# A change to a kernel

A Trainium2 kernel in raw Bass. Each change is traced through the code before it is run; then its result is given, and at the end why.

## The inputs

The reference program's inputs, by name, type and shape:

~~~text
L0_attn_a_hidden_states: float32 [8, 1024, 128]
L0_attn_a_conv_w: float32 [128, 4]
L0_attn_a_Wq: float32 [128, 64]
L0_attn_a_Wk: float32 [128, 64]
L0_attn_a_Wv: float32 [128, 128]
L0_attn_a_Wb: float32 [128, 4]
L0_attn_a_Wg: float32 [128, 128]
L0_attn_a_norm_w: float32 [32]
L0_attn_a_Wo: float32 [128, 128]
L0_attn_b_W_rkv: float32 [128, 384]
L0_attn_b_b_rkv: float32 [384]
L0_attn_b_W_o: float32 [128, 128]
L0_attn_b_b_o: float32 [128]
L0_attn_b_nu_log: float32 [128]
L0_attn_b_gamma_log: float32 [128]
L0_ffn_router_w: float32 [8, 128]
L0_ffn_w_fc: float32 [8, 128, 512]
L0_ffn_b_fc: float32 [8, 512]
L0_ffn_w_proj: float32 [8, 512, 128]
L0_ffn_b_proj: float32 [8, 128]
~~~

## The kernel

This version passes the check below. Parts that the changes do not touch are left out, as marked.

~~~python
from contextlib import ExitStack
import concourse.bass as bass
from concourse import mybir
F32 = mybir.dt.float32
F32R = mybir.dt.float32r
U32 = mybir.dt.uint32
ALU = mybir.AluOpType
ACT = mybir.ActivationFunctionType
AXX = mybir.AxisListType.X
P = 128
D = 128
HEADS = 4
DK = 16
DKP = 32
DV = 32
RH = DV + DK
C = 32
# ... lines 18 to 23 left out
def bc(ap, axis, n):
    v = ap.unsqueeze(axis)
    shape = list(v.shape)
    shape[axis] = n
    return v.to_broadcast(shape)
class Chain:
    def __init__(self, eng, sem):
        self.eng, self.sem, self.base, self.k = eng, sem, 0, 0
    def mark(self, ins):
        ins.then_inc(self.sem, 1)
        self.k += 1
        return self.k
    def link(self, ins):
        self.mark(ins)
        self.wait()
    def wait(self, k=None):
        self.eng.wait_ge(self.sem, self.base + (self.k if k is None else k))
    def enter(self, i, per):
        self.done, self.per, self.k = self.base + self.k, per, 0
        self.base = i * per + self.done
    def leave(self, n):
        assert self.k == self.per, f"{self.k} links in the body, {self.per} stated"
        self.base, self.k = self.done + n * self.per, 0
def hybrid_kernel(nc, ap, out, phases=4):
    assert phases == 4
    B, L, _ = ap["hidden"].shape
    NB = B * L // P
    BPB = L // P
    E, _, HID = ap["w_fc"].shape
    HC = HID // P
    GB = 4
    GT = GB * P
    HB = GB // 2
    HT = HB * P
    N_HALVES = (2 * B * L - E) // HT + E
    N_FULL = (N_HALVES - E) // 2
# ... lines 60 to 65 stand in the diff
    ROW = D + 2 * E
    TO = D + E
    IR = 8
    OR = 4
    WB = 4 * HID + 2 * E
    BF, BP, OH = 4 * HID, 4 * HID + HC, 4 * HID + E
    XB = 4
    GPB = BPB // GB
    assert GPB == 2 and B == 2 * Q and L == B * P
    CG = BPB // 2
    NCK = L // C
# ... lines 77 to 80 left out
    with ctx:
        delta_ctx = ExitStack()
        def sb(name, shape, dt=F32):
            return ctx.enter_context(nc.sbuf_tensor(name, [P] + shape, dt))
# ... lines 85 to 96 left out
        iota8 = sb("iota8", [E])
        ids = sb("ids", [NB])
        first = sb("first", [E])
        restart = sb("restart", [E, BPB])
        steps = sb("steps", [NST])
        tiles = sb("tiles", [NT])
        filler = sb("filler", [ROW])
        ones_row = sb("ones_row", [P])
# ... lines 105 to 118 left out
        before = sb("before", [P])
# ... lines 120 to 143 left out
        run = sb("run", [2, E, BPB])
# ... lines 145 to 147 left out
        slot_u = sb("slot_u", [2, 2, BPB], U32)
# ... lines 149 to 184 left out
        oT = sb1("oT", [GT])
        def flat(v):
            return v.rearrange("p s t -> p (s t)")
        def diagonal_blocks(t, i, what):
            start, dims = {
                "ml": (0, [[C, i], [1, i]]),
                "row": (C * i, [[1, i]]),
                "row out": (i, [[C, i]]),
            }[what]
            return bass.AP(tensor=t[:, :, :].tensor, offset=t[:, :, :].offset + start,
                           ap=[list(t[:, :, :].ap[0]), [SUB * C + SUB, 2]] + dims)
        delta_ctx.close()
        n_e = sb("n_e", [E])
        over = sb("over", [E, NST])
        pairs = sb("pairs", [E])
        took_to = sb("took_to", [E])
        took = sb("took", [E])
        halves = sb("halves", [E])
# ... lines 203 to 208 stand in the diff
        row0 = sb("row0", [E])
        in_e = sb("in_e", [NT, E])
        in_f = sb("in_f", [NT, E])
        tab = sb("tab", [2, NT])
        tab_u = sb("tab_u", [2, NT], U32)
        end_u = sb("end_u", [E], U32)
        hidf = sb("hidf", [2, HC, GT])
        lin_ctx = ExitStack()
        lin = lin_ctx.enter_context(nc.sbuf_tensor("lin", [P, 4, L], F32))
        l_yT, l_r0, l_r1, l_x = (lin[:, k, :] for k in range(4))
# ... lines 219 to 222 left out
        rs1 = lin_ctx.enter_context(nc.sbuf_tensor("rs1", [P, 2 * L], F32))
        l_oT = lin_ctx.enter_context(nc.sbuf_tensor("l_oT", [P, 2, GT], F32))
        lin_ctx.close()
        fin_ctx = ExitStack()
        fin = fin_ctx.enter_context(nc.sbuf_tensor("fin", [P, B - 1, 2 * L], F32))
        fin_ctx.close()
        wb = sb("wb", [XB, WB], F32R)
        xt = sb("xt", [XB, GB, ROW])
        yTh = sb("yTh", [2, GT], F32R)
        yTl = sb("yTl", [2, GT], F32R)
        hidh = sb("hidh", [2, HC, GT], F32R)
        hidl = sb("hidl", [2, HC, GT], F32R)
        out_t = sb("out_t", [2, GT])
# ... lines 236 to 238 left out
        idt = sb("idt", [IR, GB], U32)
# ... lines 240 to 250 left out
        xs = nc.dram_tensor("xs", [SPARE + GT, ROW], F32, kind="Internal").ap()
        res = [nc.dram_tensor(f"res{m}", [2 * B * L, D], F32, kind="Internal").ap() for m in range(2)]
        SEMS = {}
        def s(name):
            if name not in SEMS:
                SEMS[name] = sem(name)
            return SEMS[name]
# ... lines 258 to 291 left out
        R_VAR = 10
# ... lines 293 to 301 left out
        R_SEND = (25, 23, 32, 33)
        SLOTS = 42
        BK_O, BK_P, BK_B, BK_A = 4, 5, 6, 7
        def route_banks(g):
            return (BK_P,) * 4 if g < B else (0, 0, 1, 1)
        WS0, QS0, KV0 = 0, 2 * DV, 0
# ... lines 308 to 313 stand in the diff
        N_PREP = 2 * E
# ... lines 315 to 321 stand in the diff
            if k in short_at:
                column.append(N_FULL + short_at[k])
            else:
                column.append(fulls)
                fulls += 1
        def blocks_of(t):
            return GB if column[t % NT] < N_FULL else HB
        def puts(t, p):
            return sum(blocks_of(k) for k in range(t) if k % OR == p)
        def prep_in(sp, k):
            e, kind = divmod(k, 2)
            if k >= 1:
                sp.wait_ge(s("p_lo"), k)
            src = ap["w_proj"][e].rearrange("(c p) n -> p c n", p=P) if kind else ap["w_fc"][e]
            dst = raw[:, :].rearrange("p (c n) -> p c n", c=HC) if kind else raw[:, :]
            sp.dma_start(dst, src).then_inc(s("p_in"), 16)
        @block.sync
        def _(sp):
            def load_groups(k):
                g0, g1 = LOADS[k]
                for r in range(2):
                    for j in range(Q):
                        src = ap["hidden"][Q * r + j, g0 * P:g1 * P, :].rearrange("(c t) d -> t c d", t=C)
                        sp.dma_start(x_rows(j, g0, g1, r), src).then_inc(s(f"x_in{k}"), 16)
# ... lines 346 to 355 left out
            with nc.allow_non_contiguous_dma(reason="a few hundred 4-byte elements, once"):
                for dst, src in loads:
                    sp.dma_start(dst, src).then_inc(s("w_in"), 16)
            for k in range(1, len(LOADS)):
                sp.wait_ge(s(f"x_in{k - 1}"), 16 * B)
                load_groups(k)
            prep_in(sp, 0)
            for k in range(N_PREP):
                e, kind = divmod(k, 2)
                sp.wait_ge(s("p_lo"), k + 1)
                sp.dma_start(wblob[e, :, kind * 2 * HID:(kind + 1) * 2 * HID],
                             hl[:, :, :].rearrange("p z f -> p (z f)").bitcast(F32)).then_inc(s("p_out"), 16)
                if k + 1 < N_PREP:
                    prep_in(sp, k + 1)
            sp.wait_ge(s("setup_sb"), 1)
            with nc.allow_non_contiguous_dma(reason="64 bytes a partition and expert, once"):
                sp.dma_start(wblob.rearrange("e p w -> p e w")[:, :, 4 * HID:WB], cst[:, :, :]).then_inc(s("p_cst"), 16)
            sp.wait_ge(s("fillers"), 1)
            sp.dma_start(xs[SPARE:SPARE + GT, :].rearrange("(p j) c -> p j c", j=GB), bc(filler[:, :], 1, GB)).then_inc(s("spare"), 16)
# ... lines 375 to 408 stand in the diff
                    sp.dma_start(xt[:, b, 0:nb], xs[bass.ds(row, nb * P), :].rearrange("(p j) c -> p j c", j=nb))\
                        .then_inc(sm(f"x{b}"), 16)
                    if t >= t0 + ahead:
                        weights(t)
            def results_sync(m):
                for p in range(OR):
                    sp.wait_ge(s(f"moe_put{p}"), 16 * puts((m + 1) * NT, p))
                for b in range(m * B, (m + 1) * B):
                    at, landed, _ = results_at(b)
                    if 2 <= b < B:
                        sp.wait_ge(s("r_took"), b - 1)
                    for k in range(2):
                        by_row = res[m][k * B * L:(k + 1) * B * L, :].rearrange("(p n) c -> p n c", p=P)
                        sp.dma_start(rs[at][:, k], by_row[:, b % B * BPB:(b % B + 1) * BPB, :]).then_inc(s(landed), 16)
# ... lines 423 to 426 left out
            sp.wait_ge(s("stored"), 16 * B * (B // 2))
        @block.gpsimd
        def _(pool):
# ... lines 430 to 433 left out
            pool.memset(ones_row[:, :], 1.0)
# ... lines 435 to 437 left out
            pool.affine_select(out=ident[:, :], in_=ident[:, :], compare_op=ALU.not_equal, fill=1.0,
                               base=0, pattern=[[-1, P]], channel_multiplier=1)
            t_diag = t_p[:, :, :]
            pool.affine_select(out=t_diag, in_=t_diag, compare_op=ALU.not_equal, fill=1.0,
                               base=0, pattern=[[1, C], [-1, C]], channel_multiplier=0)
            pool.iota(iota8[:, :], pattern=[[1, E]], base=0, channel_multiplier=0,
                      allow_small_or_imprecise_dtypes=True)
            pool.iota(first[:, :], pattern=[[CAP, E]], base=0, channel_multiplier=0,
                      allow_small_or_imprecise_dtypes=True)
            pool.iota(steps[:, :], pattern=[[HT, NST]], base=0, channel_multiplier=0,
                      allow_small_or_imprecise_dtypes=True)
            pool.iota(tiles[:, 0:N_FULL], pattern=[[1, N_FULL]], base=0, channel_multiplier=0,
                      allow_small_or_imprecise_dtypes=True)
            pool.iota(tiles[:, N_FULL:NT], pattern=[[1, N_SHORT]], base=0, channel_multiplier=0,
                      allow_small_or_imprecise_dtypes=True)
            pool.iota(ids[:, :], pattern=[[1, NB]], base=0, channel_multiplier=NB, allow_small_or_imprecise_dtypes=True)
# ... lines 454 to 456 left out
            ch.link(pool.memset(filler[:, :], 0.0))
            pool.affine_select(out=before[:, :], in_=before[:, :], compare_op=ALU.is_ge, fill=0.0,
                               base=-1, pattern=[[1, P]], channel_multiplier=-1)
            pool.memset(restart[:, :, 0:1], 0.0)
            pool.iota(filler[:, TO:TO + E], pattern=[[0, E]], base=2 * B * L, channel_multiplier=0,
                      allow_small_or_imprecise_dtypes=True)
            ch.link(pool.affine_select(out=cst[:, :, E:2 * E], in_=cst[:, :, E:2 * E], compare_op=ALU.not_equal, fill=1.0,
                                       base=0, pattern=[[1, E], [-1, E]], channel_multiplier=0))
            ch.eng.sem_inc(s("fillers"), 1)
            for q in range(Q):
                r = slice(C * q, C * q + C)
                ins = pool.affine_select(out=m_p[r, :], in_=m_p[r, :], compare_op=ALU.is_ge, fill=0.0,
                                         base=0, pattern=[[1, C]], channel_multiplier=-1)
# ... lines 470 to 523 left out
            def moe_pool(m):
                def sm(name):
                    return s(f"moe_{name}")
                for t in range(m * NT, (m + 1) * NT):
                    pool.wait_ge(sm("row"), t + 1)
                    for j in range(blocks_of(t)):
                        pool.indirect_dma_start(
                            res[m][:, :], bass.IndirectOffsetOnAxis(idt[:, t % IR, j:j + 1], 0),
                            orow[:, t % OR, j, :], None, bounds_check=2 * B * L - 1, oob_is_err=False).then_inc(sm(f"put{t % OR}"), 16)
# ... lines 533 to 549 left out
        def _(ve):
# ... lines 551 to 553 left out
            def variances(n0, nb, var_sem, y_sem, y_at, stats=stats, mv=mv, rstd=rstd, shift=shift):
# ... lines 555 to 563 left out
                ve.tensor_scalar(rstd[:, 0:nb], mv[:, 0:nb, 1], LN_EPS, None, ALU.add).then_inc(s(var_sem), 1)
# ... lines 565 to 574 left out
            def stage_a(g, t):
# ... lines 576 to 584 left out
                for k, (dst, c0, h0) in enumerate(((kn[:, g % 3], 0, 0), (qn[:, :, :], KW, HEADS))):
                    if t == A_KN + k:
                        ve.wait_ge(s("d_rn"), g + 1)
                        ve.tensor_tensor(dst.rearrange("p n (h d) -> p n h d", d=DK),
                                         kqv[:, :, c0:c0 + KW].rearrange("p n (h d) -> p n h d", d=DK),
                                         bc(rn[:, :, h0:h0 + HEADS], 3, DK), ALU.mult).then_inc(s("d_kn"), 1)
# ... lines 591 to 602 left out
                if t == A_RK:
                    ve.wait_ge(s("d_kn"), 2 * g + 1)
                    ve.tensor_tensor(R[:, g % 2, :, :, DV:RH], kn[:, g % 3].rearrange("p n (h d) -> p n h d", d=DK),
                                     bc(beta[:, :, :], 3, DK), ALU.mult).then_inc(s("d_R"), 1)
                if t in A_GRAM:
                    c = A_GRAM.index(t)
                    ve.wait_ge(s("d_gram"), g * CG + c + 1)
                    both = slice(2 * c, 2 * c + 2)
# ... lines 611 to 613 left out
                    ve.tensor_tensor(gp[:, g % 3, both].rearrange("p n (a h) t -> p (n a) h t", h=2), grams[:, :, :, 1],
                                     bc(bc(m_p[:, :], 1, 2), 1, 4), ALU.mult).then_inc(s("d_gp"), 1)
            def row_of_inverse(g, t, step):
# ... lines 617 to 620 left out
                if 1 <= i < C and step == 0:
                    if i == 1:
                        ve.wait_ge(s("d_np"), g + 1)
                    else:
                        ch.wait(marks["row"])
# ... lines 626 to 639 left out
            def stage_b(g, t):
                if t == B_TC:
                    ch.wait(marks["row"])
# ... lines 643 to 646 left out
            def stage_c(g, t):
                for c in range(CG):
                    k = t - C_AT[c]
                    at = g * CG + c
                    both = slice(2 * c, 2 * c + 2)
                    def by_pair(v):
                        return v.rearrange("p n (a d) -> p (n a) d", d=2 * DV)
                    if k == C_V:
                        ve.wait_ge(s("d_ws"), at + 1)
                        ve.wait_ge(s("d_uw"), at + 1)
                        ve.tensor_tensor(by_pair(vp[:, at % 2]), by_pair(u[:, g % 2, both]), ps[:, 0:4, WS0:WS0 + 2 * DV],
                                         ALU.subtract).then_inc(s("d_vp"), 1)
                    if k == C_S and at + 1 < NCK:
                        ve.wait_ge(s("d_kv"), at + 1)
                        for h in range(2):
                            cols = slice(DV * h, DV * h + DV)
# ... lines 663 to 671 left out
            def post(g, half, t):
# ... lines 673 to 675 left out
                if t == P_SS[half]:
                    ve.wait_ge(s("d_osq"), g * GPB + half + 1)
                    ch.link(ve.tensor_reduce(ro[:, half], osq[:, :, :].rearrange("p n (h d) -> p (n h) d", d=DV),
                                             AXX, ALU.add))
                    ve.tensor_scalar(ro[:, half], ro[:, half], 1.0 / DV, RMS_EPS, ALU.mult, ALU.add)\
                        .then_inc(s("d_oss"), 1)
                if t == P_GATE[half]:
                    marks["gs"] = ch.mark(ve.tensor_tensor(gs4, gs4, o4, ALU.mult))
                if t == P_O[half]:
                    ch.wait(marks["gs"])
                    ve.wait_ge(s("d_ro"), g * GPB + half + 1)
                    ve.tensor_tensor(o4.rearrange("p n (h d) -> p (n h) d", d=DV),
                                     gs4.rearrange("p n (h d) -> p (n h) d", d=DV),
                                     bc(ro[:, half], 2, DV), ALU.mult).then_inc(s("d_og"), 1)
                if t == P_X[half]:
                    ve.wait_ge(s("d_out"), g * GPB + half + 1)
                    xg = x[:, g * BPB + half * GB:g * BPB + (half + 1) * GB, :]
                    ve.tensor_tensor(xg, xg, ps[:, BK_P, :].rearrange("p (n c) -> p n c", n=GB), ALU.add)\
                        .then_inc(s("d_x"), 1)
            def route_variances(g):
                if g >= B:
                    ve.wait_ge(s("l_x"), (g - B + 2) * GPB)
                variances(g % B * BPB, BPB, "moe_var", "moe_y", g * BPB, r_stats, r_mv, r_rstd, r_shift)
            def choose(g):
# ... lines 700 to 706 left out
                k = ch.mark(ins)
                ve.tensor_tensor(dlt[:, :], top[:, :, 1], top[:, :, 0], ALU.subtract).then_inc(s("moe_dlt"), 1)
                ch.wait(k)
                ch.link(ve.tensor_copy(idxf[:, :, :], idx[:, :, 0:2]))
                for k in range(2):
                    ins = ve.tensor_tensor(oh[:, k], bc(iota8[:, :], 1, BPB), bc(idxf[:, :, k], 2, E), ALU.is_equal)
                ch.link(ins)
                ve.tensor_tensor(hit[:, :, :], oh[:, 0], oh[:, 1], ALU.add).then_inc(s("moe_hit"), 1)
            def weigh(g):
# ... lines 716 to 720 left out
                for k in range(2):
                    ins = ve.tensor_tensor(ohw[:, k], oh[:, k], bc(w12[:, k, :], 2, E), ALU.mult)
                ch.link(ins)
                ch.mark(ve.tensor_tensor(ysc[:, g % 2, :, D:D + E], ohw[:, 0], ohw[:, 1], ALU.add))
                ch.mark(ve.scalar_tensor_tensor(ysc[:, g % 2, :, TO:TO + E], oh[:, 1], float(B * L),
                                                bc(ids[:, g % B * BPB:(g % B + 1) * BPB], 2, E), ALU.mult, ALU.add))
            def place(g):
# ... lines 728 to 730 left out
                base = first[:, :] if g % B == 0 else run[:, 1 - g % 2, :, BPB - 1]
                ch.link(ve.tensor_tensor(tot[:, :, 0], tot[:, :, 0], base, ALU.add))
                ch.link(ve.tensor_tensor_scan(run[:, g % 2].rearrange("p e n -> p (e n)"),
                                              restart[:, :, :].rearrange("p e n -> p (e n)"),
                                              tot[:, :, :].rearrange("p e n -> p (e n)"), 0.0, ALU.mult, ALU.add))
                ch.link(ve.tensor_tensor(pos[:, :, :], run[:, g % 2], total, ALU.subtract))
                ch.link(ve.tensor_tensor(pos[:, :, :], pos[:, :, :],
                                         ps[:, route_banks(g)[3], 0:BPB * E].rearrange("p (n e) -> p e n", n=BPB), ALU.add))
                ch.link(ve.tensor_tensor(at[:, :, :, :], oh[:, :, :, :],
                                         bc(pos[:, :, :].rearrange("p e n -> p n e"), 1, 2), ALU.mult))
                ch.link(ve.tensor_reduce(slot[:, :, :], at[:, :, :, :], AXX, ALU.add))
# ... lines 742 to 751 stand in the diff
                    weigh(g)
                if t == R_PLACE:
                    place(g)
            def prep_low(i, t):
                k = prep_piece(i, t)
                if k is not None:
                    ve.wait_ge(s("p_hi"), k + 1)
                    ve.tensor_tensor(hl[:, 1, :], raw[:, :], hl[:, 0, :].bitcast(F32), ALU.subtract)\
# ... lines 760 to 762 left out
            for h in range(2):
                ch.link(ve.tensor_reduce(mcol[:, h, :], by_head[:, h], AXX, ALU.add))
                ve.tensor_reduce(head_of[:, h, 0:1], mcol[:, h, :], AXX, ALU.add).then_inc(s("masks"), 1)
            ve.memset(S[:, 0], 0.0).then_inc(s("d_S"), 1)
            for i in range(-3, B + 1):
                for t in range(SLOTS):
# ... lines 769 to 778 left out
                        stage_r(i - 1, t)
                    if state:
                        post(i, 0, t)
                    if inverse:
                        stage_b(i + 1, t)
                    if 0 <= i + 2 < B:
# ... lines 785 to 832 stand in the diff
                def tokens_low(t):
                    ve.wait_ge(sm("yh"), t + 1)
                    if t >= 2:
                        ve.wait_ge(sm("fc"), (t - 1) * HC)
                    n = blocks_of(t) * P
                    ve.tensor_tensor(yTl[:, t % 2, 0:n], ps[:, 4, 0:n], yTh[:, t % 2, 0:n].bitcast(F32), ALU.subtract)\
                        .then_inc(sm("yl"), 1)
                def weights(t):
                    b = t % XB
                    ve.wait_ge(sm(f"w{b}"), 16 * (t // XB + 1))
                    ve.wait_ge(sm(f"x{b}"), 16 * (t // XB + 1))
                    if t >= IR:
                        ve.wait_ge(sm(f"put{t % OR}"), 16 * puts(t - IR + 1, t % OR))
                    n = blocks_of(t)
                    own = bc(bc(wb[:, b, OH:OH + E].bitcast(F32), 1, 2), 1, n)
                    ch.link(ve.tensor_tensor(wsel[:, 0:n], xt[:, b, 0:n, D:ROW].rearrange("p j (z e) -> p j z e", z=2),
                                             own, ALU.mult))
                    ch.link(ve.tensor_reduce(wts[:, t % IR, 0:n], wsel[:, 0:n], AXX, ALU.add))
                    ve.tensor_copy(idt[:, t % IR, 0:n], wts[:, t % IR, 0:n, 1]).then_inc(sm("wts"), 1)
                def hidden_low(t, c):
# ... lines 853 to 855 left out
                    n = blocks_of(t) * P
                    if c >= 2:
                        ch.link(ve.tensor_copy(hidh[:, t % 2, c, 0:n], hidf[:, t % 2, c, 0:n]))
                    ve.tensor_tensor(hidl[:, t % 2, c, 0:n], hidf[:, t % 2, c, 0:n], hidh[:, t % 2, c, 0:n].bitcast(F32), ALU.subtract)\
                        .then_inc(sm("lo"), 1)
                def rows(t):
                    ve.wait_ge(sm("oT2"), t + 1)
                    if t >= OR:
                        ve.wait_ge(sm(f"put{t % OR}"), 16 * puts(t - OR + 1, t % OR))
                    n = blocks_of(t)
                    ve.tensor_tensor(orow[:, t % OR, 0:n], ps[:, 6, 0:n * P].rearrange("p (j c) -> p j c", j=n),
                                     bc(wts[:, t % IR, 0:n, 0], 2, D), ALU.mult).then_inc(sm("row"), 1)
                t0, t1 = m * NT, (m + 1) * NT
# ... lines 869 to 874 stand in the diff
                    for c in range(HC):
                        if t < t1:
# ... lines 877 to 885 stand in the diff
                ve.wait_ge(s(landed), count)
                xb = x[:, b % B * BPB:(b % B + 1) * BPB, :]
                ch.link(ve.tensor_tensor(rs[at][:, 0], rs[at][:, 0], rs[at][:, 1], ALU.add))
                ins = ve.tensor_tensor(xb, xb, rs[at][:, 0], ALU.add)
                ins.then_inc(s("r_took"), 1)
                ve.wait_ge(s("r_took"), b + 1)
            def linrec_vector():
                def residual(b):
                    for half in range(GPB):
                        ve.wait_ge(s("l_out"), b * GPB + half + 1)
                        xg = x[:, bass.ds(b * BPB + half * GB, GB), :]
                        ve.tensor_tensor(xg, xg, ps[:, 3 + 3 * half, :].rearrange("p (n c) -> p n c", n=GB), ALU.add)\
                            .then_inc(s("l_x"), 1)
# ... lines 899 to 901 left out
                def scans(b):
                    p = b % 2
                    for half in range(GPB):
                        ve.wait_ge(s("l_k"), b * GPB + half + 1)
                        here = slice(Q * half, Q * half + Q)
# ... lines 907 to 911 left out
                    ch.mark(ve.tensor_tensor_scan(flat(l_u1), flat(l_dec), flat(l_kv), 0.0, ALU.mult, ALU.add))
                    ch.link(ve.tensor_tensor_scan(flat(l_u2), flat(l_dec), flat(l_k[p]), 0.0, ALU.mult, ALU.add))
                def ratio(b):
                    p = b % 2
                    if b + 1 < B:
                        ch.mark(ve.tensor_copy(l_k[1 - p][:, :, 0:1], l_u2[:, :, P:P + 1]))
# ... lines 918 to 920 left out
                    ch.mark(ve.tensor_copy(l_kv[:, :, 0], carry[:, :]))
# ... lines 922 to 927 left out
                    ve.tensor_tensor(l_x.rearrange("p (c q t) -> p c q t", c=CG, t=C),
# ... lines 929 to 937 left out
                for b in range(B + 2):
                    if b >= 2:
                        weigh(B + b - 2)
                        place(B + b - 2)
                    if b + 1 < B:
                        next_rows(b + 1)
# ... lines 944 to 956 stand in the diff
        @block.scalar
        def _(act):
            loads = [
                (b_rkv[:, :], ap["b_rkv"].rearrange("(t p) -> p t", p=P)),
                (nu_col[:, :], ap["nu_log"].rearrange("(p a) -> p a", a=1)),
# ... lines 962 to 994 left out
            def stage_a(g, t):
# ... lines 996 to 1007 left out
                if 0 <= half < GPB:
                    hb = slice(half * GB, (half + 1) * GB)
# ... lines 1010 to 1069 left out
            def route_turned(g):
                for half in range(GPB):
                    act.wait_ge(s("moe_yT"), g * GPB + half + 1)
                    act.copy(yTf[:, half * GT:(half + 1) * GT], ps[:, route_banks(g)[half], :]).then_inc(s("moe_yf"), 1)
# ... lines 1074 to 1083 left out
            def prep_high(i, t):
                k = prep_piece(i, t)
                if k is not None:
                    act.wait_ge(s("p_in"), 16 * (k + 1))
                    if k >= 1:
                        act.wait_ge(s("p_out"), 16 * k)
# ... lines 1090 to 1113 left out
            def moe_scalar(m):
                def sm(name):
                    return s(f"moe_{name}")
                def tokens_high(t):
# ... lines 1118 to 1120 left out
                    n = blocks_of(t) * P
                    act.copy(yTh[:, t % 2, 0:n], ps[:, 4, 0:n]).then_inc(sm("yh"), 1)
                def hidden(t, c):
# ... lines 1124 to 1128 left out
                    b_col = wb[:, t % XB, BF + c:BF + c + 1].bitcast(F32)
                    n = blocks_of(t) * P
# ... lines 1131 to 1134 left out
                def outputs(t):
# ... lines 1136 to 1138 left out
                    n = blocks_of(t) * P
                    act.activation(out_t[:, t % 2, 0:n], ps[:, 5, 0:n], ACT.Identity, bias=wb[:, t % XB, BP:BP + 1].bitcast(F32))\
                        .then_inc(sm("oT"), 1)
                t0, t1 = m * NT, (m + 1) * NT
                tokens_high(t0)
                for t in range(t0, t1 + 1):
                    if t + 1 < t1:
                        tokens_high(t + 1)
                    for c in range(HC):
                        if t < t1:
                            hidden(t, c)
                    if t > t0:
                        outputs(t - 1)
            act.wait_ge(s("moe_tab"), 1)
            for dst, src in ((w_rkv[:, :], ap["W_rkv"]), (w_o[:, :], ap["W_o"]),
                             ):
                act.dma_start(dst, src).then_inc(s("l_w"), 16)
            with nc.allow_non_contiguous_dma(reason="128 4-byte elements, once"):
                act.dma_start(bo_col[:, :], ap["b_o"].rearrange("(p a) -> p a", a=1)).then_inc(s("l_w"), 16)
            moe_scalar(0)
            def linrec_scalar():
                def rows(b):
                    act.wait_ge(s("l_rstd"), b + 1)
                    normalise(b * BPB, lambda j: y[:, j, :], rstd, shift, "l_y")
                def turned(b):
                    for half in range(GPB):
                        act.wait_ge(s("l_T"), b * GPB + half + 1)
                        act.copy(l_yT[:, half * GT:(half + 1) * GT].rearrange("p (j c t) -> p c j t", j=Q, t=C),
                                 ps[:, 0, :].rearrange("p (c j t) -> p c j t", c=CG, t=C)).then_inc(s("l_yT"), 1)
                def gates(b):
                    p = b % 2
                    for half in range(GPB):
                        hs = slice(half * GT, half * GT + GT)
# ... lines 1172 to 1219 left out
        def _(pe):
# ... lines 1221 to 1276 left out
            def apply(g, late, t):
                for k in range(2):
                    c = 2 * late + k
                    at = g * CG + c
                    if t == UW[late][k]:
# ... lines 1282 to 1284 left out
                        pe.wait_ge(s("d_kqv"), min(g + 2 + late, B) * BPB)
# ... lines 1286 to 1302 left out
            def chunk(g, c, k):
# ... lines 1304 to 1315 left out
                if k == C_KV:
                    pe.wait_ge(s("d_vp"), at + 1)
                    pe.wait_ge(s("d_oq"), at + 1)
                    if at + 1 < NCK:
                        for a in range(4):
                            for j in range(Q):
                                cols = slice(2 * DK * (a % 2), 2 * DK * (a % 2) + 2 * DK)
# ... lines 1323 to 1339 left out
            def post(g, half, t):
                if t == P_T[half]:
                    pe.wait_ge(s("moe_slot"), g if half == 0 else max(g - 1, 0))
                    pe.wait_ge(s("d_og"), g * GPB + half + 1)
                    pe.wait_ge(s("d_x"), g * GPB + half)
# ... lines 1345 to 1353 left out
            def route_turn(g):
                for half in range(GPB):
                    pe.wait_ge(s("moe_yf"), g * GPB + half)
                    if g < B:
                        pe.wait_ge(s("d_x"), (g + 1) * GPB)
                    else:
                        pe.wait_ge(s("l_x"), (g - B + 2) * GPB)
# ... lines 1361 to 1411 left out
            def moe_tensor(m):
                def sm(name):
                    return s(f"moe_{name}")
                def turn(t):
                    pe.wait_ge(sm(f"x{t % XB}"), 16 * (t // XB + 1))
# ... lines 1417 to 1421 left out
                def up(t):
                    b, n = t % XB, blocks_of(t) * P
                    pe.wait_ge(sm(f"w{b}"), 16 * (t // XB + 1))
# ... lines 1425 to 1445 left out
                def back(t):
                    pe.wait_ge(sm("oT"), t + 1)
                    if t >= 1:
                        pe.wait_ge(sm("row"), t)
# ... lines 1450 to 1452 left out
                t0, t1 = m * NT, (m + 1) * NT
# ... lines 1454 to 1464 left out
            def linrec_tensor():
# ... lines 1466 to 1475 left out
                def inputs(b, half):
                    pe.wait_ge(s("l_yT"), b * GPB + half + 1)
                    if b >= 1:
                        pe.wait_ge(s("l_kv"), (b - 1) * GPB + half + 1)
                        pe.wait_ge(s("l_x"), b * GPB)
# ... lines 1481 to 1498 left out
                pe.sem_inc(s("l_x"), GPB)
# ... lines 1500 to 1531 left out
def kernel(**inputs):
# ... lines 1533 to 1537 left out
    for short, name in _NAMES.items():
        a = np.ascontiguousarray(inputs[name])
        arrays[f"in_{short}"] = a
        aps[short] = nc.dram_tensor(f"in_{short}", a.shape, F32, kind="ExternalInput").ap()
# ... lines 1542 to 1545 left out
~~~

## The check

Each version is built for the chip and then run in the instruction-level simulator with its race detector on. The run must end, and the outputs must be finite and agree with the reference within bounds. A version can fail by a data race, a semaphore race, a deadlock, NaN or inf, wrong values, a read of memory that it has not written, or a refusal by the build. The simulator fills memory that was never written with NaN and refuses most reads of bytes that still belong to an earlier tile.

## Change 1, to the kernel above

~~~diff
--- before.py
+++ after.py
@@ -60,6 +60,9 @@
     N_SHORT = N_HALVES - 2 * N_FULL
     assert N_SHORT >= E
     NT = N_FULL + N_SHORT
+    N_EARLY = 8
+    N_LATE = N_FULL - N_EARLY
+    assert (2 * (B - 1) * L - E * (GT - 1)) // GT >= N_EARLY
     NST = B * L // HT
     CAP = B * L + HT
     SPARE = E * CAP
@@ -203,6 +206,8 @@
         q_end = sb("q_end", [E])
         q_at = sb("q_at", [E])
         row1 = sb("row1", [E])
+        base = sb("base", [E])
+        tab1_u = sb("tab1_u", [2, N_EARLY], U32)
         t_e = sb("t_e", [E])
         t_end = sb("t_end", [E])
         t_at = sb("t_at", [E])
@@ -308,6 +313,7 @@
         def rows_of(k):
             return slice(C * k, C * k + C)
         N_W = 17
+        TABLE_AT = 2
         LOADS = ((0, 1), (1, 2), (2, 4), (4, 6), (6, 8))
         def x_rows(j, g0, g1, r):
             return x_g[rows_of(j), g0:g1, :, r, :].rearrange("p g c d -> p (g c) d")
@@ -315,7 +321,7 @@
         PREP = (16, 38)
         def prep_piece(i, t):
             return 2 * (i + 2) + PREP.index(t) if t in PREP and 0 <= i + 2 < E else None
-        short_at = {round(j * (NT - 1) / (N_SHORT - 1)): j for j in range(N_SHORT)}
+        short_at = {N_EARLY + round(j * (NT - 1 - N_EARLY) / (N_SHORT - 1)): j for j in range(N_SHORT)}
         assert len(short_at) == N_SHORT
         column, fulls = [], 0
         for k in range(NT):
@@ -375,34 +381,49 @@
             def moe_sync(m):
                 def sm(name):
                     return s(f"moe_{name}")
-                sp.wait_ge(sm("ends"), m + 1)
-                for e in range(E):
-                    end = sp.value_load(end_u[0:1, e:e + 1], min_val=0, max_val=SPARE - HT)
-                    sp.dma_start(xs[bass.ds(end, HT), :].rearrange("(p j) c -> p j c", j=HB), bc(filler[:, :], 1, HB))\
-                        .then_inc(sm("filled"), 16)
-                if m == 0:
-                    sp.wait_ge(s("p_out"), 16 * N_PREP)
-                    sp.wait_ge(s("p_cst"), 16)
+                def fill_ends():
+                    sp.wait_ge(sm("ends"), m + 1)
+                    for e in range(E):
+                        end = sp.value_load(end_u[0:1, e:e + 1], min_val=0, max_val=SPARE - HT)
+                        sp.dma_start(xs[bass.ds(end, HT), :].rearrange("(p j) c -> p j c", j=HB), bc(filler[:, :], 1, HB))\
+                            .then_inc(sm("filled"), 16)
+                def entry(row, t):
+                    k = column[t - m * NT]
+                    return tab1_u[0:1, row, k:k + 1] if k < N_EARLY else tab_u[0:1, row, k:k + 1]
                 def weights(t):
-                    b, k = t % XB, column[t - m * NT]
-                    e = sp.value_load(tab_u[0:1, 1, k:k + 1], min_val=0, max_val=E - 1)
+                    b = t % XB
+                    e = sp.value_load(entry(1, t), min_val=0, max_val=E - 1)
                     if t >= XB:
                         sp.wait_ge(sm("wts"), t - XB + 1)
                         sp.wait_ge(sm("oT"), t - XB + 1)
                     sp.dma_start(wb[:, b, :].bitcast(F32), wblob[bass.ds(e, 1)].rearrange("a p w -> p (a w)"))\
                         .then_inc(sm(f"w{b}"), 16)
-                t0, ahead = m * NT, 2
-                sp.wait_ge(sm("tab"), m + 1)
+                def sent(p, groups):
+                    sp.wait_ge(sm(f"sent{p}"), 16 * 2 * BPB * groups)
+                t0, ahead, fill_at = m * NT, 2, 4
+                if m == 0:
+                    sp.wait_ge(s("p_out"), 16 * N_PREP)
+                    sp.wait_ge(s("p_cst"), 16)
+                    sp.wait_ge(s("d_x"), GPB * B)
+                else:
+                    sp.wait_ge(s("l_x"), GPB * (B + 1))
+                sp.wait_ge(sm("tab1"), m + 1)
                 for t in range(t0, t0 + ahead):
                     weights(t)
-                sp.wait_ge(sm("filled"), 16 * E * (m + 1))
-                for p in range(2):
-                    sp.wait_ge(sm(f"sent{p}"), 16 * 2 * BPB * (B // 2) * (m + 1))
-                if m == 0:
-                    sp.wait_ge(s("spare"), 16)
+                sent(0, (m + 1) * B // 2)
+                sent(1, (m + 1) * B // 2 - 1)
                 for t in range(t0, t0 + NT):
-                    b, k, nb = t % XB, column[t - t0], blocks_of(t)
-                    row = sp.value_load(tab_u[0:1, 0, k:k + 1], min_val=0, max_val=SPARE)
+                    b, nb = t % XB, blocks_of(t)
+                    if t - t0 == fill_at:
+                        fill_ends()
+                    if t - t0 == N_EARLY - ahead:
+                        sp.wait_ge(sm("tab"), m + 1)
+                    if t - t0 == N_EARLY:
+                        sp.wait_ge(sm("filled"), 16 * E * (m + 1))
+                        sent(1, (m + 1) * B // 2)
+                        if m == 0:
+                            sp.wait_ge(s("spare"), 16)
+                    row = sp.value_load(entry(0, t), min_val=0, max_val=SPARE)
                     if t >= XB:
                         sp.wait_ge(sm("T"), t - XB + 1)
                         sp.wait_ge(sm("wts"), t - XB + 1)
@@ -742,10 +763,79 @@
                 if g >= 2:
                     ve.wait_ge(s(f"moe_sent{g % 2}"), 16 * 2 * BPB * (g // 2))
                 ve.tensor_copy(slot_u[:, g % 2], slot[:, :, :]).then_inc(s("moe_slot"), 1)
+            def count_steps(have, base_row, what):
+                ch.link(ve.tensor_tensor(n_e[:, :], have, base_row, ALU.subtract))
+                ch.link(ve.tensor_tensor(over[:, :, :], bc(steps[:, :], 1, E), bc(n_e[:, :], 2, NST), what))
+            def spans(cols, ks, at_e, end_e):
+                n = cols.stop - cols.start
+                ve.tensor_tensor(in_e[:, cols, :], bc(tiles[:, ks], 2, E), bc(at_e[:, :], 1, n), ALU.is_ge)
+                return ve.tensor_tensor(in_f[:, cols, :], bc(tiles[:, ks], 2, E), bc(end_e[:, :], 1, n), ALU.is_ge)
+            def rows_of_tiles(cols, ks, size, row_e):
+                n = cols.stop - cols.start
+                return ve.scalar_tensor_tensor(in_f[:, cols, :], bc(tiles[:, ks], 2, E), float(size), bc(row_e[:, :], 1, n),
+                                               ALU.mult, ALU.add)
+            def tile_experts(cols, n):
+                ch.link(ve.tensor_tensor(in_e[:, cols, :], in_e[:, cols, :], in_f[:, cols, :], ALU.subtract))
+                ch.link(ve.tensor_tensor(in_f[:, cols, :], in_e[:, cols, :], bc(iota8[:, :], 1, n), ALU.mult))
+                ch.link(ve.tensor_reduce(tab[:, 1, cols], in_f[:, cols, :], AXX, ALU.add))
+            def tile_rows(cols):
+                ch.link(ve.tensor_tensor(in_f[:, cols, :], in_f[:, cols, :], in_e[:, cols, :], ALU.mult))
+                ch.link(ve.tensor_reduce(tab[:, 0, cols], in_f[:, cols, :], AXX, ALU.add))
+            early = slice(0, N_EARLY)
+            late = slice(N_EARLY, N_FULL)
+            short = slice(N_FULL, NT)
+            def early_table(m):
+                count_steps(run[:, B % 2, :, BPB - 1], first[:, :], ALU.is_le)
+                ch.link(ve.tensor_reduce(t_e[:, :], over[:, :, 2:NST].rearrange("p e (k z) -> p e k z", z=2)[:, :, :, 0],
+                                         AXX, ALU.add))
+                ch.link(ve.tensor_tensor_scan(t_end[:, :], ones_row[:, 0:E], t_e[:, :], 0.0, ALU.mult, ALU.add))
+                ve.tensor_scalar(took_to[:, :], t_end[:, :], float(N_EARLY), None, ALU.min)
+                ch.link(ve.tensor_tensor(t_at[:, :], t_end[:, :], t_e[:, :], ALU.subtract))
+                ch.link(ve.tensor_scalar(took[:, :], t_at[:, :], float(N_EARLY), None, ALU.min))
+                ch.link(ve.tensor_tensor(took[:, :], took_to[:, :], took[:, :], ALU.subtract))
+                ve.scalar_tensor_tensor(row0[:, :], t_at[:, :], float(-GT), first[:, :], ALU.mult, ALU.add)
+                ve.scalar_tensor_tensor(base[:, :], took[:, :], float(GT), first[:, :], ALU.mult, ALU.add)
+                ch.link(spans(early, early, t_at, t_end))
+                tile_experts(early, N_EARLY)
+                ch.link(rows_of_tiles(early, early, GT, row0))
+                tile_rows(early)
+                ve.tensor_copy(tab1_u[:, :, :], tab[:, :, early]).then_inc(s("moe_tab1"), 1)
+            def route_table(m):
+                last = run[:, 1 - B % 2, :, BPB - 1]
+                ve.tensor_copy(end_u[:, :], last).then_inc(s("moe_ends"), 1)
+                count_steps(last, base[:, :], ALU.is_lt)
+                ve.tensor_reduce(t_e[:, :], over[:, :, :], AXX, ALU.add)
+                ch.link(ve.tensor_reduce(pairs[:, :], over[:, :, :].rearrange("p e (k z) -> p e k z", z=2)[:, :, :, 1],
+                                         AXX, ALU.add))
+                ch.link(ve.tensor_tensor_scan(t_end[:, :], ones_row[:, 0:E], pairs[:, :], 0.0, ALU.mult, ALU.add))
+                ve.tensor_scalar(took_to[:, :], t_end[:, :], float(N_LATE), None, ALU.min)
+                ch.link(ve.tensor_tensor(t_at[:, :], t_end[:, :], pairs[:, :], ALU.subtract))
+                ch.link(ve.tensor_scalar(took[:, :], t_at[:, :], float(N_LATE), None, ALU.min))
+                ch.link(ve.tensor_tensor(took[:, :], took_to[:, :], took[:, :], ALU.subtract))
+                ve.scalar_tensor_tensor(row0[:, :], t_at[:, :], float(-GT), base[:, :], ALU.mult, ALU.add)
+                ve.scalar_tensor_tensor(row1[:, :], took[:, :], float(GT), base[:, :], ALU.mult, ALU.add)
+                ch.link(ve.scalar_tensor_tensor(halves[:, :], took[:, :], -2.0, t_e[:, :], ALU.mult, ALU.add))
+                ch.link(ve.tensor_tensor_scan(q_end[:, :], ones_row[:, 0:E], halves[:, :], 0.0, ALU.mult, ALU.add))
+                ch.link(ve.tensor_tensor(q_at[:, :], q_end[:, :], halves[:, :], ALU.subtract))
+                ve.tensor_scalar(row0[:, :], row0[:, :], float(-SPARE), None, ALU.add)
+                ch.link(ve.scalar_tensor_tensor(row1[:, :], q_at[:, :], float(-HT), row1[:, :], ALU.mult, ALU.add))
+                ch.mark(ve.tensor_scalar(row1[:, :], row1[:, :], float(-SPARE), None, ALU.add))
+                spans(late, slice(0, N_LATE), t_at, t_end)
+                ch.link(spans(short, short, q_at, q_end))
+                both = slice(N_EARLY, NT)
+                tile_experts(both, NT - N_EARLY)
+                rows_of_tiles(late, slice(0, N_LATE), GT, row0)
+                ch.link(rows_of_tiles(short, short, HT, row1))
+                tile_rows(both)
+                ch.link(ve.tensor_scalar(tab[:, 0, both], tab[:, 0, both], float(SPARE), None, ALU.add))
+                ve.tensor_copy(tab_u[:, :, both], tab[:, :, both]).then_inc(s("moe_tab"), 1)
             def stage_r(g, t):
                 if t == R_VAR:
                     ve.wait_ge(s("d_x"), (g + 1) * GPB)
                     route_variances(g)
+                if t == R_VAR + 1 and g == B - 1:
+                    ve.wait_ge(s("p_out"), 16 * N_PREP)
+                    early_table(0)
                 if t == R_CHOOSE:
                     choose(g)
                 if t == R_WEIGH:
@@ -785,48 +875,6 @@
                         stage_a(i + 2, t)
                     if 0 <= i + 3 < B:
                         stage_l(i + 3, t)
-            def route_table(m):
-                def sm(name):
-                    return s(f"moe_{name}")
-                def table():
-                    last = run[:, 1 - B % 2, :, BPB - 1]
-                    ve.tensor_copy(end_u[:, :], last).then_inc(sm("ends"), 1)
-                    ch.link(ve.tensor_tensor(n_e[:, :], last, first[:, :], ALU.subtract))
-                    ch.link(ve.tensor_tensor(over[:, :, :], bc(steps[:, :], 1, E), bc(n_e[:, :], 2, NST), ALU.is_lt))
-                    ve.tensor_reduce(t_e[:, :], over[:, :, :], AXX, ALU.add)
-                    ch.link(ve.tensor_reduce(pairs[:, :], over[:, :, :].rearrange("p e (k z) -> p e k z", z=2)[:, :, :, 1],
-                                             AXX, ALU.add))
-                    ch.link(ve.tensor_tensor_scan(t_end[:, :], ones_row[:, 0:E], pairs[:, :], 0.0, ALU.mult, ALU.add))
-                    ve.tensor_scalar(took_to[:, :], t_end[:, :], float(N_FULL), None, ALU.min)
-                    ch.link(ve.tensor_tensor(t_at[:, :], t_end[:, :], pairs[:, :], ALU.subtract))
-                    ch.link(ve.tensor_scalar(took[:, :], t_at[:, :], float(N_FULL), None, ALU.min))
-                    ch.link(ve.tensor_tensor(took[:, :], took_to[:, :], took[:, :], ALU.subtract))
-                    ve.scalar_tensor_tensor(row0[:, :], t_at[:, :], float(-GT), first[:, :], ALU.mult, ALU.add)
-                    ve.scalar_tensor_tensor(row1[:, :], took[:, :], float(GT), first[:, :], ALU.mult, ALU.add)
-                    ch.link(ve.scalar_tensor_tensor(halves[:, :], took[:, :], -2.0, t_e[:, :], ALU.mult, ALU.add))
-                    ch.link(ve.tensor_tensor_scan(q_end[:, :], ones_row[:, 0:E], halves[:, :], 0.0, ALU.mult, ALU.add))
-                    ch.link(ve.tensor_tensor(q_at[:, :], q_end[:, :], halves[:, :], ALU.subtract))
-                    ve.tensor_scalar(row0[:, :], row0[:, :], float(-SPARE), None, ALU.add)
-                    ch.link(ve.scalar_tensor_tensor(row1[:, :], q_at[:, :], float(-HT), row1[:, :], ALU.mult, ALU.add))
-                    ch.mark(ve.tensor_scalar(row1[:, :], row1[:, :], float(-SPARE), None, ALU.add))
-                    for cols, at_e, end_e in ((slice(0, N_FULL), t_at, t_end), (slice(N_FULL, NT), q_at, q_end)):
-                        n = cols.stop - cols.start
-                        ve.tensor_tensor(in_e[:, cols, :], bc(tiles[:, cols], 2, E), bc(at_e[:, :], 1, n), ALU.is_ge)
-                        ins = ve.tensor_tensor(in_f[:, cols, :], bc(tiles[:, cols], 2, E), bc(end_e[:, :], 1, n), ALU.is_ge)
-                    ch.link(ins)
-                    ch.link(ve.tensor_tensor(in_e[:, :, :], in_e[:, :, :], in_f[:, :, :], ALU.subtract))
-                    ch.link(ve.tensor_tensor(in_f[:, :, :], in_e[:, :, :], bc(iota8[:, :], 1, NT), ALU.mult))
-                    ch.link(ve.tensor_reduce(tab[:, 1], in_f[:, :, :], AXX, ALU.add))
-                    for cols, size, row_e in ((slice(0, N_FULL), GT, row0), (slice(N_FULL, NT), HT, row1)):
-                        n = cols.stop - cols.start
-                        ins = ve.scalar_tensor_tensor(in_f[:, cols, :], bc(tiles[:, cols], 2, E), float(size),
-                                                      bc(row_e[:, :], 1, n), ALU.mult, ALU.add)
-                    ch.link(ins)
-                    ch.link(ve.tensor_tensor(in_f[:, :, :], in_f[:, :, :], in_e[:, :, :], ALU.mult))
-                    ch.link(ve.tensor_reduce(tab[:, 0], in_f[:, :, :], AXX, ALU.add))
-                    ch.link(ve.tensor_scalar(tab[:, 0], tab[:, 0], float(SPARE), None, ALU.add))
-                    ve.tensor_copy(tab_u[:, :, :], tab[:, :, :]).then_inc(sm("tab"), 1)
-                table()
             def moe_vector(m):
                 def sm(name):
                     return s(f"moe_{name}")
@@ -869,6 +917,8 @@
                 weights(t0)
                 tokens_low(t0)
                 for t in range(t0, t1 + 2):
+                    if t - t0 == TABLE_AT:
+                        route_table(m)
                     if t + 1 < t1:
                         weights(t + 1)
                         tokens_low(t + 1)
@@ -877,9 +927,6 @@
                             hidden_low(t, c)
                         if c == 1 and t >= t0 + 2:
                             rows(t - 2)
-            ve.wait_ge(s("d_x"), GPB * B)
-            ve.wait_ge(s("p_out"), 16 * N_PREP)
-            route_table(0)
             moe_vector(0)
             def add_results(b):
                 at, landed, count = results_at(b)
@@ -944,13 +991,14 @@
                     if 1 <= b <= B:
                         residual(b - 1)
                         route_variances(B + b - 1)
+                    if b == B:
+                        early_table(1)
                     if b < B:
                         scans(b)
                         ratio(b)
                     if 1 <= b <= B:
                         choose(B + b - 1)
             linrec_vector()
-            route_table(1)
             moe_vector(1)
             for b in range(B, 2 * B):
                 add_results(b)
~~~

### Trace

1. The diff, hunk by hunk.
 - Constants: `N_EARLY = 8`, `N_LATE`, and an assert.
 - New SBUF buffers `base` [E] and `tab1_u` [2, 8] U32.
 - `TABLE_AT = 2`.
 - `short_at` shifted by `N_EARLY`.
 - `moe_sync`: the fills move to tile 4, a new wait on `moe_tab1` is added, the `moe_tab` wait moves to tile 6, `sent` is split, and new waits on `d_x` and `l_x` appear.
 - Vector helpers `early_table` and `route_table`, over `n_e`, `over`, `in_e`, `in_f`, `tab`, `tab_u`.
 - `stage_r` calls `early_table(0)` at slot 11 of g = B-1.
 - The old `route_table` is removed.
 - `moe_vector` calls `route_table(m)` at its trip `TABLE_AT`.
 - The waits and the call before `moe_vector(0)` are removed.
 - `linrec_vector` calls `early_table(1)` at b == B, and the call before `moe_vector(1)` is removed.

2. Constants. BPB = 8 gives L = 1024, and L == B*P gives B = 8. Taking E = 8 as an example: N_HALVES = 63 + 8 = 71, N_FULL = 31, N_SHORT = 9, NT = 40, N_LATE = 23. The assert gives (14336 - 4088)//512 = 20 >= 8. `short_at` keys run from 8 to 39 in steps of about 3.9, so they are distinct. `column[0..7]` is 0..7, so `entry` uses `tab1_u` for the first eight tiles and `tab_u` afterwards.

3. Does `early_table(0)` read the right running totals? B % 2 = 0, so it reads `run[:, 0]`, written by `place(6)`. `place(7)` writes `run[:, 1]`. For m = 1, `place(14)` comes at the top of trip b = 8, before `early_table(1)`. The totals are right on both calls.

4. Is the early arithmetic sound? `over[:, :, 2:NST]` takes steps 2, 4, ..., which are multiples of 512 starting at 512. With `is_le` the count is floor(n/512), so an early tile holds only rows already assigned by groups 0..6. `base = first + GT * took` begins the later count. The remaining halves are at most 71 - 16 = 55 = 2*23 + 9, so the late and short columns suffice. A link follows each dependent stage, and unlinked writes such as `took_to` sit ahead of later links before they are read.

5. Do the new buffers alias live delta memory? `n_e` and its followers are allocated after `delta_ctx.close()`. Slot `R_VAR` waits `d_x` at `(g + 1) * GPB` = 16 for g = 7, and the call follows a wait on `p_out` at 16 * N_PREP. Those are the two waits that preceded the old call, so the guard moves with the writes. The membership of the router buffers in `delta_ctx` is on left-out lines.

6. Could the early `xt` reads race with group 7's scatter into `xs`? The early rows lie below the totals after group 6; group 7 writes above them. `sent(0, 4)` and `sent(1, 3)` cover groups 0..6. The count for parity 1 cannot be filled by group 7 in place of group 5, because `place` waits `16 * 2 * BPB * (g // 2)` before publishing `slot_u`. The Trainium skill's DMA page warns that a shared semaphore may be filled by a later DMA; that line closes the case here.

7. Does the sync queue itself progress in m = 0? It waits `p_out`, `p_cst`, `d_x` >= 16, `moe_tab1` >= 1, loads the weights of tiles 0 and 1, then x for tiles 0..3. At tile 4 `fill_ends` waits `moe_ends` >= 1, which comes from `route_table(0)`. So sync stops at tile 4 until Vector reaches its trip 2. Vector's trips 0 and 1 need only tiles 0..2, which are already loaded. As far as sync and Vector are concerned this is consistent.

8. What else waits on the table that moved? `moe_tab` is waited on by sync at tile 6, and by a line in the scalar block that the diff leaves alone: `act.wait_ge(s("moe_tab"), 1)`. It stands before the `w_rkv` and `w_o` loads, and `moe_scalar(0)` follows those loads on the same queue. In the old order Vector ran `route_table(0)` before `moe_vector(0)`, so the increment came before anything Vector needed from ScalarE's phase.

9. Question: can Vector reach the increment now without ScalarE? After the delta loop, `moe_vector(0)` begins with `weights(t0)` and then `tokens_low(t0)`. The latter's first line is `ve.wait_ge(sm("yh"), t + 1)`, that is `moe_yh` >= 1. `moe_yh` is incremented at `act.copy(yTh[:, t % 2, 0:n], ps[:, 4, 0:n]).then_inc(sm("yh"), 1)` in `tokens_high`, called inside `moe_scalar(0)`. ScalarE calls it only after its `moe_tab` wait. The only printed increment of `moe_tab` is `ve.tensor_copy(tab_u[:, :, both], tab[:, :, both]).then_inc(s("moe_tab"), 1)`, at the end of `route_table`. That runs at `t - t0 == TABLE_AT`, trip 2 of a loop that starts after `tokens_low(t0)`.

10. Following the values: `moe_tab1` = 1, so sync loads x for tiles 0..3; PE can turn tile 0 into bank 4. ScalarE stands at `moe_tab` >= 1 with the semaphore at 0. Vector stands at `moe_yh` >= 1 with the semaphore at 0. `early_table` increments `moe_tab1`, a different semaphore, so it does not free ScalarE. The architecture page of the Trainium skill says each engine has its own instruction stream and that engines synchronise only through semaphores, so ScalarE's `tokens_high` cannot pass the wait standing in front of it. Vector's wait likewise stands before the route table. The cycle is closed. Sync then stops at `moe_ends`, and Pool at `moe_row`.

11. Remaining places, briefly. In m = 1 ScalarE has no `moe_tab` wait on a printed line, so that phase has no such cycle. Sync's `l_x` wait of GPB * (B + 1) = 18 matches the PE's initial 2 plus 16 residual increments. Overwriting `tab1_u` in `early_table(1)` is ordered, because Vector has consumed every tile of m = 0.

12. Weighing. The table arithmetic, aliasing guards and DRAM disjointness close on printed lines. The ScalarE wait on `moe_tab` against Vector's wait on `moe_yh` is a cycle on every schedule, met at the first tile of the first expert phase, before any output. The forecast is a deadlock.

Verdict before the run: it deadlocks (chance of passing: 3 in 100).

### Result

The version deadlocked.

~~~text
DeadlockException: Deadlock detected!
simulate(): machine quiescent with 14 timeline(s) still parked — deadlock:
  Core 0: DVE waits for ACT, ACT waits for DVE.
  Core 0: DVE is stuck at I-7688 (TensorTensor, kernel.py:886): moe_yh (Sem194) is 0 and must be >= 1. ACT I-12228 (TensorCopy, kernel.py:1170) would add 1, but comes 3 instructions after I-12224, where ACT is stuck; 79 more instructions would add to it.
  Core 0: ACT is stuck at I-12224 (DMACopy, kernel.py:1203): moe_tab (Sem130) is 0 and must be >= 1. DVE I-7781 (TensorCopy, kernel.py:831) would add 1, but comes 54 instructions after I-7688, where DVE is stuck; 1 more instruction would add to it.
  Core 0: SP is stuck at I-294 (TensorLoad, kernel.py:387): moe_ends (Sem125) is 0 and must be >= 1. DVE I-7732 (TensorCopy, kernel.py:805) would add 1, but comes 24 instructions after I-7688, where DVE is stuck; 1 more instruction would add to it.
  Core 0: PE is stuck at I-20218 (Matmult, kernel.py:1468): moe_yl (Sem195) is 0 and must be >= 1. DVE I-7688 (TensorTensor, kernel.py:886) would ad
~~~

## Trying a fix

Steps 8 to 10 found this cycle: DVE I-7688 is the `moe_yh` wait in `tokens_low(t0)`, and ACT I-12224 is the first `w_rkv` load, held by `moe_tab` at 0. The SP and PE lines follow from DVE's stop; the PE line is cut.

~~~diff
--- before.py
+++ after.py
@@ -1198,5 +1198,5 @@
                     if t > t0:
                         outputs(t - 1)
-            act.wait_ge(s("moe_tab"), 1)
+            act.wait_ge(s("moe_slot"), B)
             for dst, src in ((w_rkv[:, :], ap["W_rkv"]), (w_o[:, :], ap["W_o"]),
                              ):
~~~

`place(B - 1)` brings `moe_slot` to B = 8 before `moe_vector(0)`, so ScalarE no longer depends on its own expert phase. On Vector's queue that increment still follows the waits on `d_x` and `p_out`, keeping the old guard for memory reused by the loads. `moe_tab1` would come before `place(B - 1)`. The main risk is a fault in the earlier tile loads or fills that the deadlock hid, or a reuse of memory on left-out lines. Chance of passing: 83 in 100.

The patched version passed the check.

The patched version passed in the simulator, not run on a chip. The pass confirms that Vector's `moe_slot` increments reach B without ScalarE's expert phase. It cures the cycle and keeps the early table. The `w_rkv` and `w_o` loads still wait for `place(B - 1)`, which may be later than they need. What memory they reuse is on left-out lines, so the forecast's guard is likely rather than shown.

## Why change 1 failed

A wait placed ahead of a phase must not count an increment that another engine makes only after it has used a result of that phase. The rule follows from each engine having its own in-order instruction stream, with semaphores as the only link between them. Before the change `route_table(0)` ran before `moe_vector(0)`, and that order alone protected ScalarE's wait.

A chip would hang too, for the same reason. Not run on a chip.

The trace in hindsight. The forecast was right. Steps 8 to 10 decided it, and they hold. The message also bears out the stop of SP that steps 7 and 10 expected; Pool's stop is in no printed line. Step 5 left the router buffers' place open on left-out lines, so step 12 claims too much where it says that the aliasing guards close on printed lines; step 2 took E = 8 as an example. The patched version's pass, with the early table intact, supports steps 3 to 6 and 11 for the simulator.

To carry over. When an increment is moved later on one engine, list every wait on that semaphore on the other engines, including those in untouched code, and check that none stands ahead of something the moving engine now needs before it reaches the increment.
